# A change to a kernel

A Trainium2 kernel in Tile for eight cores. Each change is traced through the code before it is run; then its result is given, and at the end why.

## The inputs

From the reference program:

~~~python
kernel_name = 'mk_adaln_d1_jaxref_r4_8ba7d6'
~~~

The reference program's inputs, by name, type and shape, before any split over the cores:

~~~text
L0_attn_x: bfloat16 [1, 4096, 256]
L0_attn_Wq: bfloat16 [256, 256]
L0_attn_Wk: bfloat16 [256, 256]
L0_attn_Wv: bfloat16 [256, 256]
L0_attn_Wo: bfloat16 [256, 256]
L0_ffn_ln_scale: bfloat16 [256]
L0_ffn_ln_bias: bfloat16 [256]
L0_ffn_attn_w: bfloat16 [256, 256]
L0_ffn_attn_b: bfloat16 [256]
L0_ffn_gate_w: bfloat16 [8, 256]
L0_ffn_w1: bfloat16 [8, 256, 1024]
L0_ffn_b1: bfloat16 [8, 1024]
L0_ffn_w2: bfloat16 [8, 1024, 256]
L0_ffn_b2: bfloat16 [8, 256]
L0_ffn_next_w: bfloat16 [256, 256]
L0_ffn_next_b: bfloat16 [256]
L0_c: bfloat16 [1, 256]
L0_wmod: bfloat16 [256, 1536]
~~~

## The kernel

This version passes the check below.

~~~python
import numpy as np
import ml_dtypes
import concourse.bass as bass
from concourse import mybir
FP32 = mybir.dt.float32
BF16 = mybir.dt.bfloat16
ALU = mybir.AluOpType
ACT = mybir.ActivationFunctionType
ENG = mybir.EngineType
AX = mybir.AxisListType
SHIFT = 48.0
DEN_MAX, DEN_MIN = 1e35, 1e-31
SCALE = 0.25
S, D, H, HD = 4096, 256, 16, 16
def input_shard_spec():
    return {}
def _consts():
    bf = ml_dtypes.bfloat16
    inv = 1.0 / 10000.0 ** (np.arange(0, HD, 2, dtype=np.float64) / HD)
    ang = np.arange(S, dtype=np.float64)[:, None] * inv[None, :]
    cos = np.repeat(np.cos(ang), 2, axis=1).T
    sin = np.repeat(np.sin(ang), 2, axis=1).T
    ktab = np.tile(np.concatenate([cos, sin], 0), (4, 1)).astype(np.float32)
    qtab = np.zeros((8, 128, 2, 512), np.float32)
    for i in range(8):
        qtab[i, :, 0] = np.tile(cos[:, i::8], (8, 1))
        qtab[i, :, 1] = np.tile(sin[:, i::8], (8, 1))
    ident = np.eye(128, dtype=np.float32)
    pk = np.zeros((128, 256), np.float32)
    qa = np.zeros((128, 256), np.float32)
    qb = np.zeros((128, 256), np.float32)
    for g2 in range(2):
        for g in range(4):
            base = g2 * 64 + g * 16
            col = g2 * 128 + g * 32
            for d in range(16):
                pk[base + d, col + d] = 1
                pk[base + d, col + 16 + d] = 1
                qa[base + d, col + d] = 1
                qb[base + d, col + 16 + d] = 1
                if d % 2 == 0:
                    qb[base + d + 1, col + d] = -1
                    qa[base + d + 1, col + 16 + d] = 1
                else:
                    qb[base + d - 1, col + d] = 1
                    qa[base + d - 1, col + 16 + d] = -1
    perm = np.concatenate([pk, qa, qb, ident], 1).astype(bf)
    mA = np.zeros((8, 128, 128), np.float32)
    mI = np.zeros((128, 18), np.float32)
    p = np.arange(128)
    for h in range(2):
        mI[64 * h : 64 * h + 16, 0:16] = np.eye(16)
        mI[64 * h : 64 * h + 32, 16] = 1
        mI[64 * h + 32 : 64 * h + 64, 17] = 1
        for i in range(8):
            for jj in range(16):
                mA[i, 64 * h + jj] = np.where(p > 8 * jj + i, -1e30, 0.0)
    mB = np.zeros((8, 128, 1024), np.float32)
    for i in range(8):
        mB[i] = np.where(np.arange(1024)[None, :] > 8 * p[:, None] + i, -1e30, 0.0)
    ei = np.zeros((128, 2, 128), np.float32)
    for t2 in range(2):
        for e4 in range(4):
            ei[t2 * 4 + e4, t2, e4 * 32 : e4 * 32 + 32] = 1
    return ktab, qtab, perm, mA.astype(bf), mI.astype(bf), mB.astype(bf), ei.astype(bf), ident
def _pack(segs):
    units, cur, room = [], [], 512
    for kt, lo, hi in segs:
        while lo < hi:
            n = min(room, hi - lo)
            cur.append((kt, lo, lo + n))
            lo += n
            room -= n
            if room == 0:
                units.append(cur)
                cur, room = [], 512
    if cur:
        units.append(cur)
    return units
UNITS_A = _pack([(kt, 16 * kt, 512) for kt in range(32)])
UNITS_B = _pack(
    [(kt, 16 * kt, 256) for kt in range(16)]
    + [(kt, max(256, 16 * kt), 384) for kt in range(24)]
    + [(kt, max(384, 16 * kt), 512) for kt in range(32)]
)
def kernel(tc, ins, outs):
    nc = tc.nc
    out = outs[0]
    x = ins["L0_attn_x"][0]
    ktab, qtab, perm, mA, mI, mB, ei, identf = _consts()
    ktab_d = nc.inline_tensor(ktab, name="ktab_c")
    qtab_d = nc.inline_tensor(qtab, name="qtab_c")
    perm_d = nc.inline_tensor(perm, name="perm_c")
    mA_d = nc.inline_tensor(mA, name="mask_a_c")
    mI_d = nc.inline_tensor(mI, name="mask_i_c")
    mB_d = nc.inline_tensor(mB, name="mask_b_c")
    ei_d = nc.inline_tensor(ei, name="ei_c")
    idf_d = nc.inline_tensor(identf, name="identf_c")
    with (
        tc.sbuf_pool(name="const", bufs=1) as cp,
        tc.sbuf_pool(name="work", bufs=2) as wp,
        tc.sbuf_pool(name="pbuf", bufs=8) as pp,
        tc.psum_pool(name="ps_s", bufs=2) as ps_s,
        tc.psum_pool(name="ps_o", bufs=1) as ps_o,
        tc.psum_pool(name="ps_m", bufs=2) as ps_m,
        tc.manual_schedule(engines={ENG.PE, ENG.Activation, ENG.DVE}),
    ):
        early_cm = tc.sbuf_pool(name="early", bufs=1)
        ep = early_cm.__enter__()
        def psm(dt=FP32):
            return ps_m.tile([128, 512 if dt == FP32 else 1024], dt, name="m", tag="m")
        perm_t = cp.tile([128, 896], BF16, name="perm_t")
        nc.sync.dma_start(out=perm_t[:], in_=perm_d[:, :])
        pid = nc.sync.partition_id()
        ident = perm_t[:, 768:896]
        cT = cp.tile([128, 2], BF16, name="cT")
        wk_n = ep.tile([128, 2, 256], BF16, name="wk_n", tag="wkn")
        wq_n = ep.tile([128, 2, 256], BF16, name="wq_n", tag="wqn")
        wv_n = ep.tile([128, 2, 256], BF16, name="wv_n", tag="wvn")
        wmod = ep.tile([128, 2, 1536], BF16, name="wmod")
        x_own = cp.tile([128, 4, 256], BF16, name="x_own")
        qt_t = ep.tile([128, 2, 512], FP32, name="qt_t")
        mA_t = cp.tile([128, 128], BF16, name="mA_t")
        mI_t = cp.tile([128, 18], BF16, name="mI_t")
        ei_t = cp.tile([128, 2, 128], BF16, name="ei_t")
        idf = cp.tile([128, 128], FP32, name="idf")
        w1 = cp.tile([128, 8, 2, 1024], BF16, name="w1")
        b1p = cp.tile([128, 1024], BF16, name="b1p")
        b2p = cp.tile([128, 256], BF16, name="b2p")
        nbp = cp.tile([128, 256], BF16, name="nbp")
        one0 = cp.tile([128, 128], BF16, name="one0")
        lnsc = cp.tile([128, 2], BF16, name="lnsc")
        lnbi = cp.tile([128, 2], BF16, name="lnbi")
        attb = cp.tile([128, 2], BF16, name="attb")
        def ldw(t, name, eng):
            eng.dma_start(out=t[:], in_=ins[name].rearrange("(k p) d -> p k d", p=128))
        xk = ep.tile([128, 4, 256], BF16, name="xk")
        ctk = ep.tile([128, 512], FP32, name="ctk")
        wm = ins["L0_wmod"].rearrange("(k p) d -> p k d", p=128)
        nc.sync.dma_start(
            out=xk[:],
            in_=x.rearrange("(c t p) d -> c p t d", c=8, p=128)[bass.ds(pid, 1)].rearrange("c p t d -> p (c t) d"),
        )
        warm = ep.tile([128, 512], BF16, name="warm")
        nc.vector.memset(warm[:], 0.0)
        wexp = ep.tile([128, 1], FP32, name="wexp")
        nc.scalar.activation(out=wexp[:], in_=warm[:, 0:1], func=ACT.Exp)
        ldw(wk_n, "L0_attn_Wk", nc.scalar)
        nc.scalar.dma_start(out=cT[:], in_=ins["L0_c"][0, :].rearrange("(k p) -> p k", p=128))
        nc.sync.dma_start(out=wmod[:, :, 0:512], in_=wm[:, :, 0:512])
        nc.sync.dma_start(
            out=x_own[:],
            in_=x.rearrange("(t p i) d -> i p t d", i=8, p=128)[bass.ds(pid, 1)].rearrange("i p t d -> p (i t) d"),
        )
        ldw(wq_n, "L0_attn_Wq", nc.sync)
        nc.sync.dma_start(out=ctk[:], in_=ktab_d[:, bass.ds(pid * 512, 512)])
        ldw(wv_n, "L0_attn_Wv", nc.sync)
        nc.sync.dma_start(out=qt_t[:], in_=qtab_d[bass.ds(pid, 1)].rearrange("i p a n -> p (i a) n"))
        nc.sync.dma_start(out=mI_t[:], in_=mI_d[:, :])
        nc.sync.dma_start(out=mA_t[:], in_=mA_d[bass.ds(pid, 1)].rearrange("i p n -> p (i n)"))
        def late_loads():
            nc.sync.dma_start(out=wmod[:, :, 512:1536], in_=wm[:, :, 512:1536])
            nc.sync.dma_start(out=idf[:], in_=idf_d[:, :])
            nc.sync.dma_start(out=ei_t[:], in_=ei_d[:, :, :])
            nc.sync.dma_start(out=b1p[0:8, :], in_=ins["L0_ffn_b1"][:, :])
            nc.sync.dma_start(out=b2p[0:8, :], in_=ins["L0_ffn_b2"][:, :])
            nc.sync.dma_start(out=nbp[0:1, :], in_=ins["L0_ffn_next_b"].rearrange("(o d) -> o d", o=1))
            for t, n in ((lnsc, "L0_ffn_ln_scale"), (lnbi, "L0_ffn_ln_bias"), (attb, "L0_ffn_attn_b")):
                nc.sync.dma_start(out=t[:], in_=ins[n].rearrange("(k p) -> p k", p=128))
        def load_w1():
            for e in range(8):
                nc.vector.memset(w1[:, e, 0, 0:1], 0.0)
                nc.sync.dma_start(out=w1[:, e], in_=ins["L0_ffn_w1"][e].rearrange("(k p) h -> p k h", p=128))
        nhalf = cp.tile([128, 8], FP32, name="nhalf")
        nc.gpsimd.memset(nhalf[:], -0.5)
        onec = cp.tile([128, 1], BF16, name="onec")
        nc.gpsimd.memset(onec[:], 1.0)
        zer = cp.tile([128, 128], BF16, name="zer")
        nc.gpsimd.memset(zer[:], 0.0)
        ex = cp.tile([128, 2], FP32, name="ex")
        sc = cp.tile([128, 2], BF16, name="sc")
        par = cp.tile([128, 2], FP32, name="par")
        modc = cp.tile([128, 4], FP32, name="modc")
        def silu():
            nc.scalar.activation(out=ex[:], in_=cT[:], func=ACT.Exp, scale=-1.0)
            nc.vector.tensor_scalar(out=ex[:], in0=ex[:], scalar1=1.0, scalar2=None, op0=ALU.add)
            nc.vector.reciprocal(out=ex[:], in_=ex[:])
            nc.vector.tensor_mul(sc[:], cT[:], ex[:])
        def mod_cols():
            mps = ps_o.tile([128, 512], FP32, name="mps", tag="ot0")
            for m in range(4):
                for k in range(2):
                    nc.tensor.matmul(
                        mps[:, m : m + 1], lhsT=wmod[:, k, 128 * m : 128 * m + 128], rhs=sc[:, k : k + 1],
                        start=(k == 0), stop=(k == 1),
                    )
            nc.scalar.copy(out=modc[:, 0:2], in_=mps[:, 0:2])
            nc.scalar.activation(out=modc[:, 2:4], in_=mps[:, 2:4], func=ACT.Identity, bias=1.0)
        WK = ep.tile([128, 2, 512], BF16, name="WK")
        WQA = ep.tile([128, 2, 512], BF16, name="WQA")
        WQB = ep.tile([128, 2, 512], BF16, name="WQB")
        WV = ep.tile([128, 2, 256], BF16, name="WV")
        def wprep(dst, src, po, n, banks):
            for dk in range(2):
                for hf in range(2):
                    nc.tensor.matmul(
                        banks[dk][:, hf * n : hf * n + n], lhsT=src[:, hf, 128 * dk : 128 * dk + 128],
                        rhs=perm_t[:, po : po + n], start=True, stop=True,
                    )
            for dk in range(2):
                nc.scalar.copy(out=dst[:, dk, :], in_=banks[dk][:, 0 : 2 * n])
        def sbanks():
            sp = ps_s.tile([128, 2, 512], FP32, name="sp", tag="sp")
            return [sp[:, 0, :], sp[:, 1, :]]
        def rstd(mv, nt, name, pool):
            ve = pool.tile([128, nt], FP32, name="ve_" + name, tag=f"ve{nt}")
            rs = pool.tile([128, nt], FP32, name="rs_" + name, tag=f"rs{nt}")
            nc.vector.tensor_scalar(out=ve[:], in0=mv[:, :, 1], scalar1=1e-5, scalar2=None, op0=ALU.add)
            nc.gpsimd.tensor_tensor(out=rs[:], in0=ve[:], in1=nhalf[:, 0:nt], op=ALU.pow)
            return rs
        Z = {}
        def normed(src, name, key):
            st = wp.tile([128, 4, 6], FP32, name="st_" + name, tag="st4")
            mv = wp.tile([128, 4, 2], FP32, name="mv_" + name, tag="mv4")
            for t in range(2):
                nc.vector.bn_stats(out=st[:, t, :], in_=src[:, t, :])
            yield
            for t in range(2, 4):
                nc.vector.bn_stats(out=st[:, t, :], in_=src[:, t, :])
            for t in range(4):
                nc.vector.bn_aggr(out=mv[:, t, :], in_=st[:, t, :])
            rs = rstd(mv, 4, name, wp)
            yield
            z = ep.tile([128, 4, 256], BF16, name="z_" + name, tag="z4", bufs=3)
            Z[key] = z
            for t in range(4):
                nc.vector.tensor_scalar(
                    out=z[:, t, :], in0=src[:, t, :], scalar1=mv[:, t, 0:1], scalar2=rs[:, t : t + 1],
                    op0=ALU.subtract, op1=ALU.mult,
                )
                if t % 2:
                    yield
        def step(g):
            if g is not None:
                next(g, None)
        hTk = [ep.tile([128, 512], BF16, name=f"hTk{k}") for k in range(2)]
        hTo = [ep.tile([128, 512], BF16, name=f"hTo{k}") for k in range(2)]
        def transp(z, acc=False):
            if acc:
                ps = [ps_o.tile([128, 1024], BF16, name=f"zt{k}", tag=f"ot{k}") for k in range(2)]
            else:
                ps = [psm(BF16) for _ in range(2)]
            for t in range(4):
                for dk in range(2):
                    nc.tensor.transpose(
                        ps[dk][:, t * 128 : t * 128 + 128], z[:, t, 128 * dk : 128 * dk + 128], ident
                    )
            return ps
        def modulate(ps, dst):
            nc.scalar.activation(
                out=dst[0][:], in_=ps[0][:, 0:512], func=ACT.Identity, scale=modc[:, 2:3], bias=modc[:, 0:1]
            )
            nc.vector.tensor_scalar(
                out=dst[1][:], in0=ps[1][:, 0:512], scalar1=modc[:, 3:4], scalar2=modc[:, 1:2], op0=ALU.mult, op1=ALU.add
            )
        KG = [cp.tile([128, 8, 512], BF16, name=f"KG{G}") for G in range(4)]
        VG = [cp.tile([128, 8, 4, 8, 17], BF16, name=f"VG{h}") for h in range(2)]
        KS = [ep.tile([128, 512], BF16, name=f"KS{G}") for G in range(4)]
        VS = [ep.tile([128, 4, 8, 17], BF16, name=f"VS{h}") for h in range(2)]
        QT = [cp.tile([128, 2, 512], BF16, name=f"QT{G}", tag=f"QT{G}") for G in range(4)]
        def kproj(G):
            ps = psm()
            for dk in range(2):
                nc.tensor.matmul(
                    ps[:], lhsT=WK[:, dk, 128 * G : 128 * G + 128], rhs=hTk[dk][:], start=(dk == 0), stop=(dk == 1)
                )
            nc.vector.tensor_tensor(out=KS[G][:], in0=ps[:], in1=ctk[:], op=ALU.mult)
        def vproj(h, act=False):
            ps = psm()
            for t in range(4):
                for dk in range(2):
                    nc.tensor.matmul(
                        ps[:, t * 128 : t * 128 + 128], lhsT=hTk[dk][:, 128 * t : 128 * t + 128],
                        rhs=WV[:, dk, 128 * h : 128 * h + 128], start=(dk == 0), stop=(dk == 1),
                    )
            copy = nc.scalar.copy if act else nc.vector.tensor_copy
            copy(out=VS[h][:, :, :, 0:16], in_=ps[:].rearrange("p (t h d) -> p t h d", t=4, h=8))
        def share(g):
            moves = [(KG[G][:], KS[G][:]) for G in (2 * g, 2 * g + 1)]
            moves.append(
                (VG[g][:].rearrange("p c t h d -> p c (t h d)"), VS[g][:].rearrange("p t h d -> p (t h d)"))
            )
            with tc.collective(
                replica_groups=[list(range(8))], shared_outs=[m[0] for m in moves], sems=len(moves)
            ) as cc:
                incs = [
                    cc.remote_dma_broadcast_einops(dst, src, remote_sem=sem, repeat="R p f -> S p R f")
                    for sem, (dst, src) in zip(cc.sems, moves)
                ]
                for sem, inc, (dst, _) in zip(cc.sems, incs, moves):
                    cc.wait_inc(sem, inc, acquire=[dst])
        def qproj(G):
            ts = []
            for k, w in enumerate((WQA, WQB)):
                ps = psm()
                for dk in range(2):
                    nc.tensor.matmul(
                        ps[:], lhsT=w[:, dk, 128 * G : 128 * G + 128], rhs=hTo[dk][:], start=(dk == 0), stop=(dk == 1)
                    )
                tt = ep.tile([128, 512], FP32, name="tq", tag=f"tq{k}")
                nc.vector.tensor_tensor(out=tt[:], in0=ps[:], in1=qt_t[:, k, :], op=ALU.mult)
                ts.append(tt)
                yield
            tq = ep.tile([128, 512], BF16, name="tqs", tag="tqs")
            nc.vector.tensor_tensor(out=tq[:], in0=ts[0][:], in1=ts[1][:], op=ALU.add)
            for k in range(2):
                nc.vector.tensor_scalar(
                    out=QT[G][:, k, :], in0=tq[:], scalar1=par[:, k : k + 1], scalar2=None, op0=ALU.mult
                )
            yield
        for h in range(2):
            nc.gpsimd.memset(VS[h][:, :, :, 16:17], 1.0)
        nk, no = normed(xk, "xk", "k"), normed(x_own, "own", "own")
        def warm_up(n):
            ps = ps_s.tile([128, 2, 512], FP32, name="sp", tag="sp")
            for _ in range(n):
                nc.tensor.matmul(ps[:, 0, :], lhsT=warm[:, 0:128], rhs=warm[:], start=True, stop=True)
        warm_up(6)
        wprep(WK, wk_n, 0, 256, sbanks())
        warm_up(4)
        step(nk)
        step(nk)
        silu()
        step(nk)
        step(nk)
        mod_cols()
        wprep(WQA, wq_n, 256, 256, sbanks())
        warm_up(3)
        zk = transp(Z["k"])
        step(no)
        modulate(zk, hTk)
        step(no)
        wprep(WQB, wq_n, 512, 256, sbanks())
        kproj(0)
        step(no)
        step(no)
        kproj(1)
        warm_up(3)
        modulate(transp(Z["own"], acc=True), hTo)
        nc.vector.tensor_copy(out=par[:], in_=mI_t[:, 16:18])
        for _ in qproj(0):
            pass
        wprep(WV, wv_n, 768, 128, sbanks())
        vproj(0, act=True)
        q1 = qproj(1)
        next(q1)
        share(0)
        for t in (b1p, b2p, nbp, one0):
            nc.gpsimd.memset(t[:], 0.0)
        nc.gpsimd.memset(one0[0:1, :], 1.0)
        late_loads()
        GA = cp.tile([128, 256], FP32, name="GA")
        SB = cp.tile([128, 256], FP32, name="SB")
        CB1 = cp.tile([128, 256], FP32, name="CB1")
        GB = cp.tile([128, 256], FP32, name="GB")
        WOP = cp.tile([128, 2, 256], BF16, name="WOP")
        WA = cp.tile([128, 2, 256], BF16, name="WA")
        WN = cp.tile([128, 2, 256], BF16, name="WN")
        def bg_mod():
            scb = ep.tile([128, 2, 128], BF16, name="scb")
            nc.vector.tensor_copy(out=scb[:], in_=sc[:].unsqueeze(2).to_broadcast([128, 2, 128]))
            tmp = ep.tile([128, 2, 256], FP32, name="gtmp", tag="tq1")
            for i, (d0, d1) in enumerate(((GA, SB), (CB1, GB))):
                ps = psm()
                for k in range(2):
                    nc.tensor.matmul(
                        ps[:], lhsT=scb[:, k, :], rhs=wmod[:, k, 512 + 512 * i : 1024 + 512 * i],
                        start=(k == 0), stop=(k == 1),
                    )
                for j, d in enumerate((d0, d1)):
                    src = ps[:, 256 * j : 256 * j + 256]
                    if d is SB:
                        nc.vector.tensor_copy(out=d[:], in_=src)
                    elif d is CB1:
                        nc.vector.tensor_scalar(out=d[:], in0=src, scalar1=1.0, scalar2=None, op0=ALU.add)
                    else:
                        nc.vector.tensor_scalar(
                            out=tmp[:, 0, :], in0=src, scalar1=0.0, scalar2=2.0, op0=ALU.is_ge, op1=ALU.mult
                        )
                        nc.vector.tensor_scalar(
                            out=tmp[:, 1, :], in0=src, scalar1=-1.0, scalar2=None, op0=ALU.mult
                        )
                        nc.vector.tensor_tensor(out=tmp[:, 1, :], in0=tmp[:, 1, :], in1=src, op=ALU.max)
                        nc.vector.tensor_scalar(
                            out=tmp[:, 1, :], in0=tmp[:, 1, :], scalar1=0.25, scalar2=None, op0=ALU.max
                        )
                        nc.vector.scalar_tensor_tensor(
                            out=d[:], in0=tmp[:, 0, :], scalar=-1.0, in1=tmp[:, 1, :], op0=ALU.add, op1=ALU.mult
                        )
                yield
        def bg_wt(dst, src, gain):
            ps = psm(BF16)
            for k in range(2):
                for hf in range(2):
                    nc.tensor.transpose(
                        ps[:, k * 256 + hf * 128 : k * 256 + hf * 128 + 128], src[:, hf, 128 * k : 128 * k + 128], ident
                    )
            for k in range(2):
                if gain is None:
                    nc.vector.tensor_copy(out=dst[:, k, :], in_=ps[:, 256 * k : 256 * k + 256])
                else:
                    nc.vector.tensor_tensor(out=dst[:, k, :], in0=ps[:, 256 * k : 256 * k + 256], in1=gain[:], op=ALU.mult)
            yield
        attb32 = cp.tile([128, 2], FP32, name="attb32")
        lnsc32 = cp.tile([128, 2], FP32, name="lnsc32")
        avg = cp.tile([128, 128], BF16, name="avg")
        nc.gpsimd.memset(avg[:], 1.0 / 256)
        def bg_wa(src):
            nc.vector.tensor_copy(out=lnsc32[:], in_=lnsc[:])
            nc.vector.tensor_copy(out=attb32[:], in_=attb[:])
            ps = psm(BF16)
            for k in range(2):
                for hf in range(2):
                    nc.tensor.transpose(
                        ps[:, k * 256 + hf * 128 : k * 256 + hf * 128 + 128], src[:, hf, 128 * k : 128 * k + 128], ident
                    )
            wt = ep.tile([128, 2, 256], BF16, name="wa_t", tag="tqs")
            nc.vector.tensor_copy(out=wt[:].rearrange("p k n -> p (k n)"), in_=ps[:, 0:512])
            ws = ep.tile([128, 2, 256], BF16, name="wa_s", tag="tq0")
            for k in range(2):
                nc.vector.tensor_scalar(
                    out=ws[:, k, :], in0=wt[:, k, :], scalar1=lnsc32[:, k : k + 1], scalar2=None, op0=ALU.mult
                )
            yield
            pm = psm()
            for k in range(2):
                nc.tensor.matmul(pm[:, 0:256], lhsT=avg[:], rhs=ws[:, k, :], start=(k == 0), stop=(k == 1))
            for m in range(2):
                for k in range(2):
                    nc.tensor.matmul(
                        pm[:, 256 + m : 257 + m], lhsT=wt[:, k, 128 * m : 128 * m + 128], rhs=lnbi[:, k : k + 1],
                        start=(k == 0), stop=(k == 1),
                    )
            for k in range(2):
                nc.vector.tensor_tensor(out=WA[:, k, :], in0=ws[:, k, :], in1=pm[:, 0:256], op=ALU.subtract)
            nc.vector.tensor_tensor(out=attb32[:], in0=attb32[:], in1=pm[:, 256:258], op=ALU.add)
            yield
        def bg_all():
            kproj(2)
            yield
            kproj(3)
            yield
            vproj(1)
            share(1)
            load_w1()
            wo_n = ep.tile([128, 2, 256], BF16, name="wo_n", tag="wkn")
            wa_n = ep.tile([128, 2, 256], BF16, name="wa_n", tag="wqn")
            wn_n = ep.tile([128, 2, 256], BF16, name="wn_n", tag="wvn")
            ldw(wo_n, "L0_attn_Wo", nc.sync)
            ldw(wa_n, "L0_ffn_attn_w", nc.sync)
            ldw(wn_n, "L0_ffn_next_w", nc.sync)
            yield
            for G in (2, 3):
                yield from qproj(G)
            yield from bg_mod()
            yield from bg_wt(WOP, wo_n, GA)
            yield from bg_wa(wa_n)
            yield from bg_wt(WN, wn_n, None)
        def to_late():
            early_cm.__exit__(None, None, None)
            late_cm = tc.sbuf_pool(name="late", bufs=1, reuse_waits="tile")
            lp = late_cm.__enter__()
            late.append(late_cm)
            late.append(lp)
            w2 = lp.tile([128, 8, 8, 256], BF16, name="w2")
            late.append(w2)
            for e in range(8):
                nc.sync.dma_start(out=w2[:, e], in_=ins["L0_ffn_w2"][e].rearrange("(k p) d -> p k d", p=128))
            ready.append(1)
        late = []
        ready = []
        OD = [cp.tile([128, 512], FP32, name=f"OD{G}", tag=f"OD{G}") for G in range(4)]
        bgq = []
        clock = [0]
        HEAVY = 101
        def add_bg(g):
            bgq.append([clock[0] + 1, g, False])
        def bg(heavy=True):
            for ent in bgq:
                if ent[0] <= clock[0] and (heavy or not ent[2]):
                    try:
                        d = next(ent[1]) or 0
                        ent[2] = d >= 100
                        ent[0] = clock[0] + d % 100
                        return True
                    except StopIteration:
                        bgq.remove(ent)
                        return bg(heavy)
            return False
        def scores(unit, G, pr):
            sp = ps_s.tile([128, 2, 512], FP32, name="sp", tag="sp")
            off = 0
            offs = []
            for kt, lo, hi in unit:
                n = hi - lo
                c, kk = kt // 4, kt % 4
                diag = lo == 16 * kt
                for hh in range(2):
                    r = slice(64 * hh, 64 * hh + 64)
                    nc.tensor.matmul(
                        sp[:, hh, off : off + n], lhsT=KG[G][r, c, 128 * kk : 128 * kk + 128], rhs=QT[G][r, pr, lo:hi],
                        start=True, stop=not diag, skip_group_check=True,
                    )
                if diag:
                    for hh in range(2):
                        r = slice(64 * hh, 64 * hh + 64)
                        nc.tensor.matmul(
                            sp[:, hh, off : off + 16], lhsT=mA_t[r, :], rhs=mI_t[r, 0:16],
                            start=False, stop=True, skip_group_check=True,
                        )
                offs.append((kt, off, lo, hi))
                off += n
            pt = pp.tile([128, 2, 512], BF16, name="pt", tag="pt")
            nc.scalar.activation(out=pt[:, :, 0:off], in_=sp[:, :, 0:off], func=ACT.Exp, scale=SCALE, bias=-SHIFT)
            return (G, pr, offs, pt)
        def pv(ot, item):
            for n_i in range(len(item[0][2])):
                for G, pr, offs, pt in item:
                    kt, off, lo, hi = offs[n_i]
                    c, kk = kt // 4, kt % 4
                    for hh in range(2):
                        g = pr + 2 * hh
                        nc.tensor.matmul(
                            ot[G][32 * g : 32 * g + 17, lo:hi], lhsT=VG[G // 2][:, c, kk, 4 * (G % 2) + g, :],
                            rhs=pt[:, hh, off : off + hi - lo], start=False, stop=(kt == 31), skip_group_check=True,
                        )
        OT = {}
        pend = []
        def flush(hook):
            it = pend.pop(0)
            G = it[0][0]
            if G not in OT:
                OT[G] = ps_o.tile([128, 512], FP32, name=f"ot{G}", tag=f"ot{G % 2}")
                nc.tensor.matmul(
                    OT[G][:], lhsT=zer[:], rhs=QT[0][:, 0, :], start=True, stop=False, skip_group_check=True
                )
            pv(OT, it)
            for kt, off, lo, hi in it[0][2]:
                if kt % 8 == 7 and lo // 128 == kt // 8:
                    t = kt // 8
                    nc.vector.tensor_copy(out=OD[G][:, 128 * t : 128 * t + 128], in_=OT[G][:, 128 * t : 128 * t + 128])
                    hook(G, t)
        def run_pass(units, groups, rate, hook, acc=0.0):
            for unit in units:
                for G in groups:
                    clock[0] += 1
                    a = scores(unit, G, 0)
                    while len(pend) >= (2 if clock[0] > 6 else 3):
                        flush(hook)
                    for _ in q1:
                        pass
                    acc += rate
                    if acc >= 2:
                        bg(False)
                    b = scores(unit, G, 1)
                    if acc >= 1:
                        acc = min(acc, 2) - 1
                        bg()
                    pend.append([a, b])
        add_bg(bg_all())
        run_pass(UNITS_A, (0, 1), 0.55, lambda G, t: None, acc=-2.0)
        X2 = [cp.tile([128, 256], FP32, name=f"X2_{t}", tag=f"X2_{t}") for t in range(4)]
        XA = [[cp.tile([128, 128], BF16, name=f"XA_{t}_{k}") for k in range(2)] for t in range(4)]
        lim = cp.tile([128, 8], FP32, name="lim")
        def post(t, fast=False):
            pt = psm()
            for G in range(4):
                nc.tensor.transpose(pt[:, 128 * G : 128 * G + 128], OD[G][:, 128 * t : 128 * t + 128], idf[:])
            ov = pt[:].rearrange("p (h d) -> p h d", d=32)
            rec = wp.tile([128, 16], FP32, name="rec")
            nc.vector.tensor_scalar(
                out=rec[:], in0=ov[:, :, 16], scalar1=DEN_MIN, scalar2=DEN_MAX, op0=ALU.max, op1=ALU.min
            )
            nc.vector.reciprocal(out=rec[:], in_=rec[:])
            on = wp.tile([128, 16, 16], BF16, name="on")
            nc.vector.tensor_tensor(
                out=on[:], in0=ov[:, :, 0:16], in1=rec[:].unsqueeze(2).to_broadcast([128, 16, 16]), op=ALU.mult
            )
            nc.vector.tensor_reduce(out=lim[:, t : t + 1], in_=ov[:, :, 16], axis=AX.X, op=ALU.max)
            nc.vector.tensor_reduce(out=lim[:, 4 + t : 5 + t], in_=ov[:, :, 16], axis=AX.X, op=ALU.min)
            yield 2
            yield from post_rest(t, on, fast)
        def post_rest(t, on, fast):
            p2 = psm(BF16)
            onf = on[:].rearrange("p h d -> p (h d)")
            for k in range(2):
                nc.tensor.transpose(p2[:, 128 * k : 128 * k + 128], onf[:, 128 * k : 128 * k + 128], ident)
            onT = wp.tile([128, 256], BF16, name="onT")
            nc.vector.tensor_copy(out=onT[:], in_=p2[:, 0:256])
            yield 1
            p3 = psm()
            for k in range(2):
                nc.tensor.matmul(
                    p3[:, 0:256], lhsT=onT[:, 128 * k : 128 * k + 128], rhs=WOP[:, k, :], start=(k == 0), stop=(k == 1)
                )
            nc.vector.tensor_tensor(out=X2[t][:], in0=p3[:, 0:256], in1=x_own[:, t, :], op=ALU.add)
            st = wp.tile([128, 6], FP32, name="st1", tag="st1")
            mv = wp.tile([128, 1, 2], FP32, name="mv1", tag="mv1")
            nc.vector.bn_stats(out=st[:], in_=X2[t][:])
            nc.vector.bn_aggr(out=mv[:, 0, :], in_=st[:])
            rs = rstd(mv, 1, f"a{t}", wp)
            y = wp.tile([128, 256], FP32, name="y")
            nc.vector.scalar_tensor_tensor(
                out=y[:], in0=X2[t][:], scalar=mv[:, 0, 0:1], in1=CB1[:], op0=ALU.subtract, op1=ALU.mult
            )
            flb = wp.tile([128, 256], BF16, name="flb")
            nc.vector.scalar_tensor_tensor(
                out=flb[:], in0=y[:], scalar=rs[:, 0:1], in1=SB[:], op0=ALU.mult, op1=ALU.add
            )
            st2 = wp.tile([128, 6], FP32, name="st2", tag="st1")
            mv2 = wp.tile([128, 1, 2], FP32, name="mv2", tag="mv1")
            nc.vector.bn_stats(out=st2[:], in_=flb[:])
            nc.vector.bn_aggr(out=mv2[:, 0, :], in_=st2[:])
            rs2 = rstd(mv2, 1, f"b{t}", wp)
            yield 2
            p4 = psm(BF16)
            for k in range(2):
                nc.tensor.transpose(p4[:, 128 * k : 128 * k + 128], flb[:, 128 * k : 128 * k + 128], ident)
            flT = wp.tile([128, 256], BF16, name="flT")
            if fast:
                nc.scalar.copy(out=flT[:], in_=p4[:, 0:256])
            else:
                nc.vector.tensor_copy(out=flT[:], in_=p4[:, 0:256])
            yield 1
            p5 = psm()
            for k in range(2):
                nc.tensor.matmul(
                    p5[:, 0:256], lhsT=flT[:, 128 * k : 128 * k + 128], rhs=WA[:, k, :], start=(k == 0), stop=(k == 1)
                )
            xa = wp.tile([128, 256], BF16, name="xa")
            nc.vector.scalar_tensor_tensor(
                out=xa[:], in0=p5[:, 0:256], scalar=rs2[:, 0:1], in1=flb[:], op0=ALU.mult, op1=ALU.add
            )
            yield 1
            p6 = [psm(BF16) for _ in range(2)]
            for k in range(2):
                nc.tensor.transpose(p6[k][:, 0:128], xa[:, 128 * k : 128 * k + 128], ident)
            for m in range(2):
                if fast and m == 0:
                    nc.scalar.activation(
                        out=XA[t][m][:], in_=p6[m][:, 0:128], func=ACT.Identity,
                        bias=attb32[:, m : m + 1],
                    )
                else:
                    nc.vector.tensor_scalar(
                        out=XA[t][m][:], in0=p6[m][:, 0:128], scalar1=attb32[:, m : m + 1],
                        scalar2=None, op0=ALU.add,
                    )
            yield HEAVY
        posts = []
        HP = [None] * 4
        def ffn1_mm(t, mh, o_all, ms=range(4)):
            e0 = 4 * (t % 2)
            for mm in ms:
                m = mh * 4 + mm
                o = o_all[:, 128 * mm : 128 * mm + 128]
                nc.tensor.matmul(
                    o, lhsT=b1p[:, 128 * m : 128 * m + 128], rhs=ei_t[:, t % 2, :], start=True, stop=False,
                    skip_group_check=True,
                )
                for e in range(4):
                    for k in range(2):
                        nc.tensor.matmul(
                            o[:, 32 * e : 32 * e + 32], lhsT=w1[:, e0 + e, k, 128 * m : 128 * m + 128],
                            rhs=XA[t][k][:, 32 * e : 32 * e + 32], start=False, stop=(k == 1), skip_group_check=True,
                        )
        def pre_ffn(t):
            yield from post(t)
            while not ready:
                yield 1
            HP[t] = late[1].tile([128, 2, 512], FP32, name=f"HP{t}", tag=f"HP{t}")
            for mh in range(2):
                ps = psm()
                ffn1_mm(t, mh, ps, (0, 1))
                if (t, mh) == (2, 1):
                    nc.vector.tensor_copy(out=HP[t][:, mh, 0:256], in_=ps[:, 0:256])
                    return
                yield HEAVY
                ffn1_mm(t, mh, ps, (2, 3))
                nc.vector.tensor_copy(out=HP[t][:, mh, :], in_=ps[:])
                yield HEAVY
        def hook(G, t):
            if G == 3:
                g = pre_ffn(t) if t < 3 else post(t, fast=True)
                if t < 3:
                    add_bg(g)
                posts.append(g)
        while bgq:
            bg()
        to_late()
        run_pass(UNITS_B, (2, 3), 2.0, hook)
        while pend:
            flush(hook)
        late_cm, lp, w2 = late
        obA = lp.tile([128, 272], BF16, name="obA")
        ob = [obA[:, 0:256]] + [lp.tile([128, 256], BF16, name=f"ob{t}", tag=f"ob{t}")[:] for t in (1, 2, 3)]
        evA = lp.tile([128, 8, 272], BF16, name="evA")
        def ffn(t, lp=lp, w2=w2, ob=ob, act=False, spare=None, direct=False):
            hg = lp.tile([128, 8, 128], BF16, name="hg", tag="hg", bufs=3)
            e0 = 4 * (t % 2)
            hv = hg[:].rearrange("p m n -> p (m n)")
            def bank(dt=FP32, half=0):
                if spare is not None and dt == FP32:
                    return spare[:, 256 * half : 256 * half + 256]
                return ps_o.tile([128, 512 if dt == FP32 else 1024], dt, name="ox", tag=f"ot{t % 2}")
            if spare is not None:
                src = [HP[t][:, 0, :], HP[t][:, 1, 0:256], spare[:, 256:512]]
                ffn1_mm(t, 1, spare, (2, 3))
                yield
            elif HP[t] is not None:
                src = [HP[t][:, mh, :] for mh in range(2)]
            else:
                sp = ps_s.tile([128, 2, 512], FP32, name="sp", tag="sp")
                src = [sp[:, 0, :], psm()[:]]
                ffn1_mm(t, 0, src[0])
                yield
            for mh in range(2):
                nc.scalar.activation(
                    out=hv[:, 512 * mh : 512 * mh + (512 if len(src) == 2 or mh == 0 else 256)], in_=src[mh], func=ACT.Gelu
                )
                if len(src) == 3 and mh == 1:
                    nc.scalar.activation(out=hv[:, 768:1024], in_=src[2], func=ACT.Gelu)
                yield
                if HP[t] is None and mh == 0:
                    ffn1_mm(t, 1, src[1])
                    yield
            p6 = bank()
            copy = nc.scalar.copy if act else nc.vector.tensor_copy
            eoT = wp.tile([128, 256], BF16, name="eoT")
            for k in range(2 if direct else 0):
                nc.tensor.matmul(
                    p6[:, 128 * k : 128 * k + 128], lhsT=b2p[:, 128 * k : 128 * k + 128], rhs=ei_t[:, t % 2, :],
                    start=(k == 0), stop=False, skip_group_check=True,
                )
            if not direct:
                nc.tensor.matmul(
                    p6[:, 0:256], lhsT=ei_t[:, t % 2, :], rhs=b2p[:], start=True, stop=False, skip_group_check=True
                )
            yield
            for ms in (range(3), range(3, 5), range(5, 8)):
                for m in ms:
                    for e in range(4):
                        hge = hg[:, m, 32 * e : 32 * e + 32]
                        for k in range(2 if direct else 0):
                            nc.tensor.matmul(
                                p6[:, 128 * k + 32 * e : 128 * k + 32 * e + 32],
                                lhsT=w2[:, e0 + e, m, 128 * k : 128 * k + 128], rhs=hge,
                                start=False, stop=(m == 7), skip_group_check=True,
                            )
                        if not direct:
                            nc.tensor.matmul(
                                p6[32 * e : 32 * e + 32, 0:256], lhsT=hge, rhs=w2[:, e0 + e, m, :],
                                start=False, stop=(m == 7), skip_group_check=True,
                            )
                if ms[0] < 5:
                    yield
            if direct:
                copy(out=eoT[:], in_=p6[:, 0:256])
            else:
                eo = wp.tile([128, 256], BF16, name="eo")
                copy(out=eo[:], in_=p6[:, 0:256])
                yield
                p7 = bank(BF16)
                for k in range(2):
                    nc.tensor.transpose(p7[:, 128 * k : 128 * k + 128], eo[:, 128 * k : 128 * k + 128], ident)
                copy(out=eoT[:], in_=p7[:, 0:256])
            yield
            p8 = bank(half=1)
            nc.tensor.matmul(p8[:, 0:256], lhsT=one0[:], rhs=nbp[:], start=True, stop=False)
            for k in range(2):
                nc.tensor.matmul(
                    p8[:, 0:256], lhsT=eoT[:, 128 * k : 128 * k + 128], rhs=WN[:, k, :], start=False, stop=(k == 1)
                )
            ge = wp.tile([128, 256], FP32, name="ge")
            nc.scalar.activation(out=ge[:], in_=p8[:, 0:256], func=ACT.Gelu)
            yield
            nc.vector.tensor_tensor(out=ge[:], in0=ge[:], in1=GB[:], op=ALU.mult)
            yield
            nc.vector.tensor_tensor(out=ob[t], in0=ge[:], in1=X2[t][:], op=ALU.add)
            yield
        def gather(*moves, late=()):
            with tc.collective(
                replica_groups=[list(range(8))], shared_outs=[m[0] for m in moves], sems=len(moves)
            ) as cc:
                incs = [
                    cc.remote_dma_broadcast_einops(dst, src, remote_sem=sem, repeat="R p f -> S p R f")
                    for sem, (dst, src, _) in zip(cc.sems, moves)
                ]
                for sem, inc, (dst, _, _) in zip(cc.sems, incs, moves):
                    cc.wait_inc(sem, inc, acquire=[dst])
            for _, _, rows in moves:
                for t, e in rows:
                    (nc.scalar if t in late else nc.sync).dma_start(
                        out=out[0, 1024 * t : 1024 * t + 1024, :].rearrange("(p i) d -> p i d", i=8), in_=e
                    )
        def drain(n):
            while bgq and n:
                clock[0] += 4
                bg()
                n -= 1
        def unsafe_columns():
            u = wp.tile([128, 8], FP32, name="unsafe")
            nc.gpsimd.tensor_scalar(out=u[:, 0:4], in0=lim[:, 0:4], scalar1=DEN_MAX, scalar2=None, op0=ALU.is_gt)
            nc.gpsimd.tensor_scalar(out=u[:, 4:8], in0=lim[:, 4:8], scalar1=DEN_MIN, scalar2=None, op0=ALU.is_lt)
            nc.gpsimd.tensor_copy(out=obA[:, 256:264], in_=u[:])
            nc.gpsimd.tensor_copy(out=obA[:, 264:272], in_=u[:])
        def unsafe_sum():
            ub = wp.tile([128, 1], BF16, name="ub")
            ui = wp.tile([1, 1], mybir.dt.int32, name="ui")
            nc.vector.tensor_reduce(out=ub[:], in_=evA[:, :, 256:272], axis=AX.XY, op=ALU.max)
            pu = psm()
            nc.tensor.matmul(pu[0:1, 0:1], lhsT=ub[:], rhs=onec[:], start=True, stop=True)
            nc.vector.tensor_scalar(out=ui[:], in0=pu[0:1, 0:1], scalar1=1.0, scalar2=None, op0=ALU.min)
            return ui
        dm = ps_s.tile([128, 2, 512], FP32, name="sp", tag="sp")
        def keep_warm(n):
            for _ in range(n):
                nc.tensor.matmul(
                    dm[:, 0, :], lhsT=zer[:], rhs=QT[0][:, 0, :], start=True, stop=True, skip_group_check=True
                )
        p3 = posts[3]
        f0, f1 = [ffn(t, act=True) for t in range(2)]
        f2 = ffn(2, act=True, spare=dm[:, 1, :])
        f3 = ffn(3, act=True, direct=True)
        def go(*gens):
            for g in gens:
                next(g, None)
        keep_warm(1)
        go(p3)
        drain(100)
        go(f0, f0, f1, f1)
        go(f0, f2, f0)
        go(p3)
        go(f2, f0)
        go(p3)
        go(f0)
        unsafe_columns()
        go(f2)
        go(f1, f1, f1, f0, f1)
        go(f0)
        go(p3)
        go(f2, f1, f2)
        go(f0, f0)
        go(p3)
        go(f1, f2, f1)
        go(p3)
        go(f2)
        go(f3, f3)
        go(f1, f2)
        go(f3, f3, f3, f2, f2)
        go(f2, f3, f3, f3, f3, f3, f3)
        ev = [evA[:, :, 0:256]]
        ev += [lp.tile([128, 8, 256], BF16, name=f"ev{t}", tag=g)[:] for t, g in ((1, "ev1"), (2, "HP0"), (3, "HP1"))]
        gather(
            (evA[:], obA[:], [(0, ev[0])]), *((ev[t], ob[t], [(t, ev[t])]) for t in (1, 2, 3)), late=(2,)
        )
        ui = unsafe_sum()
        unsafe = nc.values_load(ui[0:1, 0:1], min_val=0, max_val=1)
        late_cm.__exit__(None, None, None)
        with tc.If(unsafe > 0), tc.sbuf_pool(name="exact", bufs=1) as xp:
            w2x = xp.tile([128, 8, 8, 256], BF16, name="w2x")
            for e in range(8):
                nc.sync.dma_start(out=w2x[:, e], in_=ins["L0_ffn_w2"][e].rearrange("(k p) d -> p k d", p=128))
            mB_t = xp.tile([128, 2, 512], BF16, name="mB_t")
            nc.sync.dma_start(
                out=mB_t[:], in_=mB_d[bass.ds(pid, 1)].rearrange("i p (a n) -> p (i a) n", a=2)
            )
            def exact_heads(t):
                onx = xp.tile([128, 16, 16], BF16, name="onx", tag="onx", bufs=2)
                for h in range(16):
                    G, g = divmod(h, 4)
                    r = slice(64 * (g // 2), 64 * (g // 2) + 64)
                    lq = QT[G][r, g % 2, 128 * t : 128 * t + 128]
                    mx = xp.tile([128, 4], FP32, name="mx", tag="mx", bufs=2)
                    nm = xp.tile([128, 1], FP32, name="nm", tag="nm", bufs=2)
                    def masked(j):
                        sp = ps_s.tile([128, 2, 512], FP32, name="sp", tag="sp")
                        for k in range(2):
                            nc.tensor.matmul(
                                sp[:, k, :], lhsT=lq, rhs=KG[G][r, 2 * j + k, :], start=True, stop=True,
                                skip_group_check=True,
                            )
                        if j < t:
                            return sp
                        sm = xp.tile([128, 2, 512], FP32, name="sm", tag="sm", bufs=2)
                        nc.vector.tensor_tensor(out=sm[:], in0=sp[:], in1=mB_t[:], op=ALU.add)
                        return sm
                    for j in range(t + 1):
                        nc.vector.tensor_reduce(out=mx[:, j : j + 1], in_=masked(j)[:], axis=AX.XY, op=ALU.max)
                    nc.vector.tensor_reduce(out=nm[:], in_=mx[:, 0 : t + 1], axis=AX.X, op=ALU.max)
                    nc.vector.tensor_scalar(out=nm[:], in0=nm[:], scalar1=-SCALE, scalar2=None, op0=ALU.mult)
                    po = ps_o.tile([128, 512], FP32, name="pox", tag=f"ot{h % 2}")
                    for j in range(t + 1):
                        pe = pp.tile([128, 2, 512], BF16, name="pt", tag="pt")
                        nc.scalar.activation(out=pe[:], in_=masked(j)[:], func=ACT.Exp, scale=SCALE, bias=nm[:, 0:1])
                        pf = pe[:].rearrange("p a n -> p (a n)")
                        pst_ = psm(BF16)
                        for m in range(8):
                            nc.tensor.transpose(
                                pst_[:, 128 * m : 128 * m + 128], pf[:, 128 * m : 128 * m + 128], ident
                            )
                        pT = pp.tile([128, 2, 512], BF16, name="pt", tag="pt")
                        nc.vector.tensor_copy(out=pT[:].rearrange("p a n -> p (a n)"), in_=pst_[:])
                        for m in range(8):
                            nc.tensor.matmul(
                                po[:, 0:17], lhsT=pT[:, m // 4, 128 * (m % 4) : 128 * (m % 4) + 128],
                                rhs=VG[h // 8][:, 2 * j + m // 4, m % 4, h % 8, :], start=(j == 0 and m == 0),
                                stop=(j == t and m == 7),
                            )
                    rx = xp.tile([128, 1], FP32, name="rx", tag="rx", bufs=2)
                    nc.vector.reciprocal(out=rx[:], in_=po[:, 16:17])
                    nc.vector.tensor_scalar(
                        out=onx[:, h, :], in0=po[:, 0:16], scalar1=rx[:, 0:1], scalar2=None, op0=ALU.mult
                    )
                return onx
            for t in range(4):
                HP[t] = None
                for _ in post_rest(t, exact_heads(t), False):
                    pass
                obx = xp.tile([128, 256], BF16, name="obx", tag="obx", bufs=2)
                evx = xp.tile([128, 8, 256], BF16, name="evx", tag="evx", bufs=2)
                for _ in ffn(t, lp=xp, w2=w2x, ob={t: obx[:]}):
                    pass
                gather((evx[:], obx[:], [(t, evx[:])]))
~~~

## The check

Each version is built for the chip and then run in the instruction-level simulator with its race detector on. The run must end, and the outputs must be finite and agree with the reference within bounds. A version can fail by a data race, a semaphore race, a deadlock, NaN or inf, wrong values, a read of memory that it has not written, or a refusal by the build. The simulator fills memory that was never written with NaN and refuses most reads of bytes that still belong to an earlier tile. Tile gives a tile its slot at its first write; tiles of one tag take their slots in the order in which the code first writes them, while other ready work may be reordered; a deadlock over slots is found when the kernel is built.

## Change 1, to the kernel above

~~~diff
--- before.py
+++ after.py
@@ -680,15 +680,15 @@
                 yield 1
             HP[t] = late[1].tile([128, 2, 512], FP32, name=f"HP{t}", tag=f"HP{t}")
             for mh in range(2):
-                ps = psm()
-                ffn1_mm(t, mh, ps, (0, 1))
-                if (t, mh) == (2, 1):
-                    nc.vector.tensor_copy(out=HP[t][:, mh, 0:256], in_=ps[:, 0:256])
-                    return
-                yield HEAVY
-                ffn1_mm(t, mh, ps, (2, 3))
-                nc.vector.tensor_copy(out=HP[t][:, mh, :], in_=ps[:])
-                yield HEAVY
+                for ms in ((0, 1), (2, 3)):
+                    if (t, mh, ms) == (2, 1, (2, 3)):
+                        return
+                    ps = psm()
+                    ffn1_mm(t, mh, ps, ms)
+                    nc.vector.tensor_copy(
+                        out=HP[t][:, mh, 128 * ms[0] : 128 * ms[0] + 256], in_=ps[:, 128 * ms[0] : 128 * ms[0] + 256]
+                    )
+                    yield HEAVY + (t < 2)
         def hook(G, t):
             if G == 3:
                 g = pre_ffn(t) if t < 3 else post(t, fast=True)
~~~

### Trace

Step 1. Inventory; there is one hunk, inside `pre_ffn`.
- Before: one `psm()` tile (pool `ps_m`, tag "m", two slots, one bank each) per `mh`, filled in two halves with a `yield HEAVY` between, then one 512-column copy. After: a loop over `ms in ((0, 1), (2, 3))` with a fresh `psm()` per half and a 256-column copy of that half.
- The early exit for t=2 moves from inside (2,1) to the top of trip (2,1,(2,3)), so a yield now precedes it.
- The yield becomes `HEAVY + (t < 2)`: 102 for t=0 and 1, 101 for t=2.
- Touched: PSUM tag "m", SBUF tiles `HP0..HP2`, and the `bgq` times. No semaphore, DMA or pool size changes.

Step 2. Indices. For ms=(0,1), `ms[0]` is 0 and the copy covers columns 0:256. For ms=(2,3), `ms[0]` is 2 and it covers 256:512. `ffn1_mm` writes `o_all[:, 128 * mm : 128 * mm + 128]` for mm in ms, so trip one writes 0:256 and trip two writes 256:512. The destination `HP[t][:, mh, 128*ms[0] : +256]` stays inside 512. Each column read was written in that same tile: the second tile's columns 0:256 are neither written nor read. Weight column `m = mh * 4 + mm` is unchanged, so mh=1, mm=3 gives m=7 and lands at HP[:,1,384:512], as before.

Step 3. Does the fresh bank upset accumulation? Each mm begins with the bias matmul, `start=True`, over its 128 columns. The Trainium skill's PSUM page says the first matmul clears the written-bits of the whole 2 KiB bank in the quadrants it writes, but not the data. In trip (2,3): mm=2 starts, then eight accumulations follow (four e, two k) on 32-column pieces; the mm=3 start clears mm=2's bits, but mm=2's group is already complete. Its data stays and nothing adds to it later. In the new half tile the first write is the `start=True` bias, so stale bits from the slot's former user do not matter. The sums equal the earlier ones.

Step 4. Copy legality. DVE reads fp32 from one PSUM tensor and writes fp32 SBUF, 256 columns, offsets 0 or 1024 bytes. Only one PSUM input is used. That is legal.

Step 5. Early exit. The test `(t, mh, ms) == (2, 1, (2, 3))` compares tuples with tuples and is true once. For t=2 the trips are (0,(0,1)), (0,(2,3)), (1,(0,1)), then return. HP[2][:,1,256:512] is never written. Who reads it? f2 has `spare=dm[:, 1, :]`, and its `src = [HP[t][:, 0, :], HP[t][:, 1, 0:256], spare[:, 256:512]]` takes the last quarter from `ffn1_mm(t, 1, spare, (2, 3))`. The unwritten quarter has no reader. f0 and f1 read both whole halves, and t=0 and t=1 run all four trips.

Step 6. Yield codes. In `bg`, `ent[2] = d >= 100` is true for 101 and 102; `ent[0] = clock[0] + d % 100` gives a delay of 1 or 2. So heaviness is kept and t<2 merely waits one clock more. No value is decoded as something else.

Step 7. Does the slower pace reorder the posts dangerously, given two-slot tags such as "rs1", "flb" and "m"? UNITS_B holds 2176+2624+3648 = 8448 columns, 17 units, so 34 items, clocks 0 to 33 counted from the pass. The hook for t=0 comes from unit 2 (piece kt=7, lo=112), G=3, item 5, flushed at clock 7; t=1 from unit 4, item 9, at clock 11; t=2 from unit 9, item 19, at clock 21; t=3 at the end.
Trip for t=0: steps at 8, 10, 11, 13, 14, 15, heavy at 16, 18, 20, 22, end at 24. t=1: 12, 14, 15, 17, 18, 19; at 20 the single heavy call goes to t=0, so heavy at 21, 23, 25, 27, end 29. t=2: 22, 24, 25, 27, 28, 29, heavy at 30, 31, 32, end 33.
Light steps still take the `bg(False)` call, which skips heavy entries, so their clocks do not move. `rs2` of t=0 lives from 11 to 14 and t=1 makes its own at 15; t=1's lives 15 to 18 and t=2's begins at 25. No overlap in excess of the slots appears.

Step 8. Could anything be unfinished when read? If a leftover entry stands after the pass, `drain(100)` raises the clock by 4 and calls `bg()` per trip until `bgq` is empty. The few steps left fit well within 100, and `go(f0, f0, f1, f1)` comes after it. The generators of f0 to f3 evaluate `HP[t]` at their first `next`, also after the drain, so the branch on `HP[t] is not None` holds.

Step 9. The extra yield for t=2: its last `next` raises StopIteration, `bgq.remove(ent)` and `return bg(heavy)` follow. The loop is left at once, so mutation of the list during iteration is harmless.

Step 10. Slot deadlock on tag "m". Two slots; PE and DVE keep the written order. Formerly `ps` was held over a yield while other posts took slots. Now allocation, matmuls and the DVE copy sit in one step with no yield, so each tile's only reader is issued before any later "m" tile. A later first write on PE waits for a DVE copy standing earlier in DVE order, which itself waits only on earlier work. `post`'s `pt`, `p2` to `p5`, and the pair `p6` also close within their steps. No cycle forms; one tile lifetime is actually shorter.

Step 11. Bank conflict. PE writing the next half uses the other slot, hence another bank, while DVE copies; reuse of the same slot waits on the copy through Tile's tracking. The PSUM page requires ordering by bank, and the tile release provides it.

Step 12. HP's slot. The first write of HP[t] is now the 256-column copy after the first trip; it still follows `to_late()`, because `while not ready` precedes it and `ready.append(1)` is in `to_late`. `ev2` and `ev3` reuse tags HP0 and HP1 only after f0 and f1 have read theirs. The second copy to HP[t] touches disjoint columns. Size is the same, so no space changes.

Step 13. Weighing. No fault is found. The riskiest access is the second half's copy from a tile only half written, closed by the matching slice `ps[:, 128 * ms[0] : 128 * ms[0] + 256]` with `ffn1_mm(t, mh, ps, ms)`; next is the missing quarter of HP[2], closed by `HP[t][:, 1, 0:256]` in `ffn`. The forecast is a pass.

Verdict before the run: it passes the check (chance of passing: 95 in 100).

### Result

The version passed the check.

## Why change 1 passed

A near version deadlocked:

~~~text
concourse.bass_interp.DeadlockException: Deadlock detected!
Tile m_3153 (needed by I-3154, InstMatmult from kernel.py::578) is waiting for a slot of tag 'm' (without tag= or offset=, a tile's tag is its name) of pool 'ps_m' (bufs=2); all of that tag's slots are held by m_3022, m_3101.
If the tiles on a line above must be live at the same time, raise bufs= for their tag or give some of them another tag.
Core 0, ins I-3155, InstMatmult from kernel.py::578 deadlocked waiting for instruction I-3154, InstMatmult from kernel.py::578 to start in instruction I-3155
[cut]
~~~

From that version to this one:

~~~diff
--- before.py
+++ after.py
@@ -681,13 +681,13 @@
             HP[t] = late[1].tile([128, 2, 512], FP32, name=f"HP{t}", tag=f"HP{t}")
             for mh in range(2):
-                ps = psm()
-                ffn1_mm(t, mh, ps, (0, 1))
-                if (t, mh) == (2, 1):
-                    nc.vector.tensor_copy(out=HP[t][:, mh, 0:256], in_=ps[:, 0:256])
-                    return
-                yield HEAVY + (t < 2)
-                ffn1_mm(t, mh, ps, (2, 3))
-                nc.vector.tensor_copy(out=HP[t][:, mh, :], in_=ps[:])
-                yield HEAVY + (t < 2)
+                for ms in ((0, 1), (2, 3)):
+                    if (t, mh, ms) == (2, 1, (2, 3)):
+                        return
+                    ps = psm()
+                    ffn1_mm(t, mh, ps, ms)
+                    nc.vector.tensor_copy(
+                        out=HP[t][:, mh, 128 * ms[0] : 128 * ms[0] + 256], in_=ps[:, 128 * ms[0] : 128 * ms[0] + 256]
+                    )
+                    yield HEAVY + (t < 2)
         def hook(G, t):
             if G == 3:
~~~

The delicate place is tag "m" of `ps_m`: `bufs=2`, with PE and DVE held to written order. By Tile's rule, a slot stays taken until its tile's last accessor.

With `HEAVY + (t < 2)`, the heavy trips of t=0 fall at clocks 16, 18, 20, 22 and those of t=1 at 21, 23, 25, 27, counted from the pass. The near version held `ps` over the yield, so t=0's mh=1 tile lived from 20 to 22 and t=1's first from 21 to 23. At 22 `bg(False)` runs the light `post(2)` first, and its `pt = psm()` is a third tile. Its transposes stand on PE ahead of the `ffn1_mm(t, mh, ps, (2, 3))` that would let t=0's tile go, so the wait never ends.

The message gives that shape: m_3153 waits while m_3022 and m_3101 hold both slots. Counted back from the hunk header's line 681, `kernel.py::578` is the `nc.tensor.transpose(pt[...])` of `post`, so m_3153 is a `pt`. By the clocks only the `pt` of t=2 meets two held tiles, so m_3022 and m_3101 are the `ps` of t=0 and of t=1.

Here the `psm()`, the matmuls and the closing `tensor_copy` all precede the `yield`, so no "m" tile of `pre_ffn` survives one. The `p6` pair also fits: `p6[0]` has its own reader and frees without `p6[1]`. The result shows a simulator pass; a chip was not run.

The trace in hindsight. The forecast was right. Step 10 decided it: `ps` is closed inside one step, so no later "m" tile waits on work written after it. Recounted: 8448 columns, 17 units, hooks at 7, 11 and 21, and the heavy clocks 16 to 22, 21 to 27 and 30 to 32 all agree, as do the eight accumulations per mm. Step 7's clocks, applied to a `ps` held over a yield, give the near version's collision at 22, which the trace did not draw out. The pass settles, for the simulator, the unwritten quarter of HP[2] and the half-written banks. No step rested on a left-out line.

To carry over. When the pacing of interleaved generators changes, list the clocks at which each holds a PSUM tile across a yield and count the live tiles of that tag against `bufs`; a tile whose last reader precedes the yield adds to that count only within its own step.
